# A change to a kernel

A Trainium2 kernel in Tile for eight cores. Each change is traced through the code before it is run; then its result is given, and at the end why.

## The inputs

From the reference program:

~~~python
kernel_name = 'mk_conv_preact_d2_conv_nchw192_r2_d7508c'
~~~

The reference program's inputs, by name, type and shape, before any split over the cores:

~~~text
x: bfloat16 [8, 96, 48, 48]
L0_conv_in_proj_w: bfloat16 [384, 96]
L0_conv_conv_w: bfloat16 [192, 1, 3, 3]
L0_conv_conv_b: bfloat16 [192]
L0_conv_x_proj_w: bfloat16 [4, 44, 192]
L0_conv_dt_w: bfloat16 [4, 192, 12]
L0_conv_dt_b: bfloat16 [4, 192]
L0_conv_A_logs: bfloat16 [768, 16]
L0_conv_Ds: bfloat16 [768]
L0_conv_ln_w: bfloat16 [192]
L0_conv_ln_b: bfloat16 [192]
L0_conv_out_proj_w: bfloat16 [96, 192]
L1_conv_w_qkv: bfloat16 [288, 96]
L1_conv_w_dw: bfloat16 [288, 1, 3, 3]
L1_conv_w_proj: bfloat16 [96, 96]
~~~

## The kernel

This version passes the check below. Parts that the changes do not touch are left out, as marked.

~~~python
import numpy as np
import ml_dtypes
import concourse.bass as bass
from concourse import mybir
from concourse.kernels.custom_comms import mesh
BF = mybir.dt.bfloat16
F32 = mybir.dt.float32
ALU = mybir.AluOpType
AF = mybir.ActivationFunctionType
AX = mybir.AxisListType
NB = 8
C = 96
DI = 192
H = 48
W = 48
L = H * W
TS = L // 8
OWN = DI // 8
HD = 12
SCALE = HD ** -0.5
GROUPS = [list(range(8))]
ALL8 = ("core_a", "core_b", "hbm")
KBASE = {0: 0, 2: 24, 1: 64, 3: 88}
POOL_HC = (3, 6, 9)
DEBT = 3.0
AT0 = 12.6
QK_LIMIT = 12.0
AT1 = 23.0
def input_shard_spec():
    return {
        "L0_conv_dt_w": (None, ALL8, None),
        "L0_conv_dt_b": (None, ALL8),
    }
def _tables():
    bf = ml_dtypes.bfloat16
    mask = np.zeros((8, 96, 2), np.float32)
    mask[1:, :, 0] = 1.0
    mask[:7, :, 1] = 1.0
    sel = np.zeros((128, 3, 32), np.float32)
    for p in range(128):
        for g in range(3):
            sel[p, g, 8 * g + p // 16] = 1.0
    gavg = np.zeros((96, 96), np.float32)
    for a in range(96):
        for b in range(96):
            if a // 3 == b // 3:
                gavg[a, b] = 1.0 / 3.0
    nb = np.zeros((128, 128), np.float32)
    for p in range(128):
        for q in range(128):
            if p // 32 == q // 32 and p % 32 < 24 and q % 32 < 24 and (p % 32) // 12 == (q % 32) // 12:
                nb[p, q] = 1.0
    cen = np.zeros((96, 2, 2, 96), np.float32)
    for a in range(2):
        for o in range(2):
            cen[:, a, o, :] = -1.0 / DI
            if a == o:
                cen[:, a, o, :] += np.eye(96)
    seln = np.zeros((8, 96), np.float32)
    for h in range(8):
        seln[h, 12 * h:12 * h + 12] = 1.0
    return dict(mask=mask, sel=sel.astype(bf), gavg=gavg,
                nb=nb.astype(bf), cen=cen, seln=seln.astype(bf),
                ident=np.eye(128, dtype=np.float32).astype(bf))
def kernel(tc, ins, outs):
    nc = tc.nc
    out = outs[0]
    x = ins["x"]
    pid = nc.partition_id()
    tab = {k: nc.inline_tensor(v, name="tab_" + k) for k, v in _tables().items()}
    with (
        tc.sbuf_pool(name="wts", bufs=1) as wp,
        tc.sbuf_pool(name="big", bufs=1) as bp,
        tc.tile_pool(name="dram", bufs=2, space=bass.MemoryType.DRAM) as dp,
        tc.psum_pool(name="ps", bufs=1) as pp,
    ):
        def work():
            return pp.tile([128, 512], F32, name="wk", tag="wk", bufs=2)
        TMP = {"xpd": "Br", "inw": "Cr", "cen": "dr", "xpB": "ur", "opw": "h", "wpr": "h"}
        NBUF = {"Br": 2, "Cr": 2, "dr": 2, "ur": 2, "h": 3}
        def setup_tile(name, shape, dt):
            if name in TMP:
                return bp.tile(shape, dt, name=name, tag=TMP[name], bufs=NBUF[TMP[name]])
            return wp.tile(shape, dt, name=name)
        def load(name, shape, src, dt=BF, eng=None):
            t = setup_tile(name, shape, dt)
            (eng or nc.sync).dma_start(out=t[:], in_=src)
            return t
        xo = bp.tile([96, L], BF, name="xo", tag="xxall", bufs=2)
# ... lines 90 to 103 left out
        dtb16 = wp.tile([128, 1], BF, name="dtb16")
# ... lines 105 to 107 left out
        al16 = wp.tile([128, 4, 3], BF, name="al16")
# ... lines 109 to 111 left out
        ds16 = wp.tile([96, 2, 4], BF, name="ds16")
# ... lines 113 to 119 left out
        wq = wp.tile([64, 96], BF, name="wq")
        dwq = wp.tile([64, 9], BF, name="dwq")
# ... lines 122 to 126 left out
        wpr = load("wpr", [96, 96], ins["L1_conv_w_proj"][:, :], eng=nc.gpsimd)
        nb = load("nb", [128, 128], tab["nb"][:, :])
        cen = load("cen", [96, 2, 2, 96], tab["cen"][:, :, :, :], F32)
        cenb = wp.tile([96, 2, 2, 96], BF, name="cenb")
        nc.vector.tensor_copy(cenb[:], cen[:])
        seln = load("seln", [8, 96], tab["seln"][:, :])
        def const(name, val, p=128):
            t = wp.tile([p, 1], F32, name=name)
            nc.vector.memset(t[:], val)
            return t
# ... lines 137 to 139 left out
        ones96 = wp.tile([96, 96], BF, name="ones96")
        nc.vector.memset(ones96[:], 1.0)
        def gn_coeffs(mv, ab, tagp):
            e2 = bp.tile([96, 2], F32, name="gne", tag="gne", bufs=2)
            nc.vector.tensor_mul(e2[:, 1:2], mv[:, 0:1], mv[:, 0:1])
            nc.vector.tensor_add(e2[:, 1:2], e2[:, 1:2], mv[:, 1:2])
            nc.vector.tensor_copy(e2[:, 0:1], mv[:, 0:1])
            ps = work()
            nc.tensor.matmul(ps[0:96, 0:2], gavg[:], e2[:], start=True, stop=True)
            g = bp.tile([96, 4], F32, name="gng", tag="gng", bufs=2)
# ... lines 150 to 156 left out
        st = bp.tile([96, 5, 6], F32, name="st1")
        for i in range(5):
            nc.vector.bn_stats(st[:, i, :], xo[:, 512 * i:min(512 * i + 512, L)])
        mv1 = bp.tile([96, 2], F32, name="mv1")
        nc.vector.bn_aggr(mv1[:], st[:])
        ab1 = bp.tile([96, 2], F32, name="ab1")
        gn_coeffs(mv1, ab1, "x")
        abg = wp.tile([96, 8, 2], F32, name="abg")
        mesh.tile_mesh_allgather_device(tc, abg[:], ab1[:], "R P F -> S P R F", replica_groups=GROUPS, stream="y")
        abm = wp.tile([96, 2, 8, 2], F32, name="abm")
        for e in range(2):
            nc.vector.tensor_scalar_mul(abm[:, e, :, :], abg[:], mask[:, 0, e:e + 1])
        W1T = wp.tile([96, 9, 2, 96], BF, name="W1T")
        t9 = bp.tile([96, 2, 9, 96], BF, name="t9", tag="xxall", bufs=2)
# ... lines 171 to 174 left out
        def transposes(dst2d, srcs, copy_eng):
            n = len(srcs)
            for i0 in range(0, n, 8):
                m = min(8, n - i0)
                ps = pp.tile([128, 8, 128], BF, name="tp", tag="wk", bufs=2)
                wmax = 0
                for j in range(m):
                    s = srcs[i0 + j]
                    r, cc = s.shape[0], s.shape[1]
                    wmax = r
                    nc.tensor.transpose(ps[0:cc, j, 0:r], s, ident[0:r, 0:r])
                copy_eng(dst2d[:, i0 * wmax:(i0 + m) * wmax].rearrange("p (m r) -> p m r", m=m), ps[0:96, 0:m, 0:wmax])
        def acopy(o, i):
            nc.scalar.activation(o, i, AF.Copy)
        def vcopy(o, i):
            nc.vector.tensor_copy(o, i)
        transposes(W1T[:].rearrange("p t a o -> p (t a o)"), [t9[:, a, t, :] for t in range(9) for a in range(2)], acopy)
        WzT = wp.tile([96, 2, 96], BF, name="WzT")
        transposes(WzT[:].rearrange("p a o -> p (a o)"), [inw[:, 2 + a, :] for a in range(2)], vcopy)
        cb = wp.tile([96, 2], F32, name="cb")
        nc.vector.tensor_copy(cb[:], cb16[:])
        WBC = wp.tile([96, 2, 128], BF, name="WBC")
        transposes(WBC[:].rearrange("p a o -> p (a o)"), [xpB[:, 96 * a:96 * a + 96] for a in range(2)], vcopy)
        Wdt = wp.tile([96, 2, 2, 64], BF, name="Wdt")
        nc.vector.memset(Wdt[:], 0.0)
        psd = work()
        for a in range(2):
            for o in range(2):
# ... lines 203 to 207 left out
        dtb = wp.tile([128, 1], F32, name="dtb")
        nc.vector.tensor_copy(dtb[:], dtb16[:])
        Acol = wp.tile([128, 4, 3], F32, name="Acol")
        nc.scalar.activation(Acol[:], al16[:], AF.Exp)
        nc.vector.tensor_scalar_mul(Acol[:], Acol[:], -1.0)
        dsum = wp.tile([96, 2], F32, name="dsum")
        nc.vector.tensor_reduce(dsum[:], ds16[:], axis=AX.X, op=ALU.add)
        cend = wp.tile([96, 2, 2, 96], BF, name="cend")
        for a in range(2):
            nc.vector.tensor_scalar_mul(cend[:, a, :, :], cen[:, a, :, :], dsum[:, a:a + 1])
        lnw = wp.tile([96, 2], F32, name="lnw")
        lnb = wp.tile([96, 2], F32, name="lnb")
        nc.vector.tensor_copy(lnw[:], lnw16[:])
        nc.vector.tensor_copy(lnb[:], lnb16[:])
        WoT = wp.tile([96, 2, 96], BF, name="WoT")
        transposes(WoT[:].rearrange("p a o -> p (a o)"), [opw[:, 96 * a:96 * a + 96] for a in range(2)], vcopy)
        WqT = wp.tile([96, 9, 64], BF, name="WqT")
        t9q = bp.tile([64, 9, 96], BF, name="t9q", tag="xxall", bufs=2)
# ... lines 226 to 228 left out
        WpT = wp.tile([96, 96], BF, name="WpT")
        transposes(WpT[:], [wpr[:]], vcopy)
        xnp = [wp.tile([96, 8, 52], BF, name=f"xnp{i}") for i in range(2)]
        pad2 = [wp.tile([96, 50, 52], BF, name=f"pad2{i}") for i in range(1)]
        vaug = [wp.tile([128, 18, 32], BF, name=f"vaug{i}") for i in range(2)]
        nc.gpsimd.memset(pad2[0][:], 0.0)
        qq1 = wp.tile([64, L], BF, name="qq")
        kk1 = wp.tile([64, L], BF, name="kk")
# ... lines 237 to 243 left out
        def at(t, fn, *args):
            units.append((t, len(units), fn, args))
        S = [dict() for _ in range(NB)]
        for b in range(NB):
            S[b]["qkd"] = dp.tile([128, 576], BF, name=f"qkd{b}", bufs=1)
            S[b]["vd"] = dp.tile([128, 576], BF, name=f"vd{b}", bufs=1)
            S[b]["xd"] = dp.tile([2, 96, 8, 288], BF, name=f"xd{b}", bufs=1)
            S[b]["bcd"] = dp.tile([128, L], BF, name=f"bcd{b}", bufs=1)
            S[b]["deld"] = dp.tile([128, L], BF, name=f"deld{b}", bufs=1)
            S[b]["zxd"] = dp.tile([96, 4, 288], BF, name=f"zxd{b}", bufs=1)
            S[b]["x1d"] = dp.tile([96, 288], F32, name=f"x1d{b}", bufs=1)
        chk = {}
        acc = wp.tile([128, 576], BF, name="acc")
        accm = wp.tile([128, 1], BF, name="accm")
        chk1 = wp.tile([1, 1], F32, name="chk1")
        chk8 = wp.tile([1, 8, 1], F32, name="chk8")
        chkm = wp.tile([1, 1], F32, name="chkm")
        flag = wp.tile([1, 1], mybir.dt.int32, name="flag")
        nc.gpsimd.memset(acc[:], 0.0)
        def stage1_ld(b):
            t = bp.tile([96, 8, 48], BF, name="xs", tag="xs", bufs=2)
            S[b]["xs"] = t
            nc.sync.dma_start(out=t[:, 1:7, :], in_=xr[:, b, bass.ds(pid * 6, 6), :])
            nc.sync.dma_start(out=t[:, 0:1, :], in_=xr[:, b, bass.ds((pid * 6 + 47) % 48, 1), :])
            nc.sync.dma_start(out=t[:, 7:8, :], in_=xr[:, b, bass.ds((pid * 6 + 6) % 48, 1), :])
        def stage1_x(b):
            xp, xs = xnp[b % 2], S[b]["xs"]
            nc.vector.tensor_scalar(xp[:, 1:7, 2:50], xs[:, 1:7, :], abg[:, b, 0:1], abg[:, b, 1:2], ALU.mult, ALU.add)
            nc.vector.tensor_scalar(xp[:, 0, 2:50], xs[:, 0, :], abm[:, 0, b, 0:1], abm[:, 0, b, 1:2], ALU.mult, ALU.add)
            nc.vector.tensor_scalar(xp[:, 7, 2:50], xs[:, 7, :], abm[:, 1, b, 0:1], abm[:, 1, b, 1:2], ALU.mult, ALU.add)
        def mid_xr(b):
            t = bp.tile([96, 288], BF, name="xres", tag="xres", bufs=1)
            S[b]["xres"] = t
            zxr = bp.tile([96, 4, 288], BF, name="zxr", tag="zxr", bufs=1)
            S[b]["xxs"], S[b]["z1"] = zxr[:, 0:2, :], zxr[:, 2:4, :]
            nc.sync.dma_start(out=zxr[:], in_=S[b]["zxd"][:])
            nc.sync.dma_start(out=t[:].rearrange("p (h w) -> p h w", w=48), in_=xr[:, b, bass.ds(pid * 6, 6), :])
        def stage1_cv(b, a, tts):
            D = S[b]
            if tts[0] == 0:
                D["cv", a] = s_tile() if b in (2, 4, 6) else work()
            for t in tts:
                dy, dx = t // 3, t % 3
                nc.tensor.matmul(D["cv", a][0:96, 0:288], W1T[:, t, a, :], xnp[b % 2][:, dy:dy + 6, 1 + dx:49 + dx], start=t == 0, stop=t == 8)
        def stage1(b):
            D = S[b]
            xp = xnp[b % 2]
            zx = bp.tile([96, 4, 288], BF, name="zx", tag="zx", bufs=2)
            D["zx"] = zx
            xxs, z1 = zx[:, 0:2, :], zx[:, 2:4, :]
            for a in range(2):
                nc.scalar.activation(xxs[:, a, :], D["cv", a][0:96, 0:288], AF.Gelu, bias=cb[:, a:a + 1])
            for a in range(2):
                ps = prep_ps(b)
                nc.tensor.matmul(ps[0:96, 0:288], WzT[:, a, :], xp[:, 1:7, 2:50], start=True, stop=True)
                nc.scalar.activation(z1[:, a, :], ps[0:96, 0:288], AF.Gelu)
        def stage1_st(b):
            nc.sync.dma_start(out=S[b]["zxd"][:], in_=S[b]["zx"][:])
        def prep_ps(b):
            return work() if b < 1 else s_tile()
        def stage1_cc(b):
            D = S[b]
            xxall = bp.tile([96, 8, 576], BF, name="xxall", tag="xxall", bufs=2)
            mesh.tile_mesh_allgather_device(tc, xxall[:], D["zx"][:, 0:2, :].rearrange("p a f -> p (a f)"), "R P F -> S P R F", replica_groups=GROUPS, stream="y")
            D["xxall"] = xxall
        def prep_mm(b, lo, hi, c):
            xxall = S[b]["xxall"]
            whv = xxall[:].rearrange("p t (a h w) -> p a w t h", a=2, h=6)
            ps = prep_ps(b)
            for a in range(2):
                nc.tensor.matmul(ps[0:64, 0:288], lo(a), xxall[:, c, 288 * a:288 * a + 288], start=a == 0, stop=a == 1)
                nc.tensor.matmul(ps[64:128, 0:288], hi(a), whv[:, a, 6 * c:6 * c + 6], start=a == 0, stop=a == 1)
            return ps
        def prep_delta(b, c):
            if c == 0:
                S[b]["delta"] = bp.tile([128, L], BF, name="delta", tag="delta", bufs=2)
            ps = prep_mm(b, lambda a: Wdt[:, a, 0, :], lambda a: Wdt[:, a, 1, :], c)
            nc.scalar.activation(S[b]["delta"][:, 288 * c:288 * c + 288], ps[:, 0:288], AF.Softplus, bias=dtb[:])
        def delta_st(b):
            nc.sync.dma_start(out=S[b]["deld"][:], in_=S[b]["delta"][:])
        def delta_ld(b):
            S[b]["delta"] = bp.tile([128, L], BF, name="deltar", tag="delta", bufs=2)
            nc.sync.dma_start(out=S[b]["delta"][:], in_=S[b]["deld"][:])
        def prep_xd(b):
            D = S[b]
            for a in range(2):
                nc.sync.dma_start(out=D["xd"][a], in_=D["xxall"][:, :, 288 * a:288 * a + 288])
        def prep_ul(b):
            D = S[b]
            D["ut"] = bp.tile([128, L], BF, name="ut", tag="ut", bufs=1)
            D["du"] = bp.tile([128, L], BF, name="du", tag="du", bufs=2)
            src = D["xd"][:].rearrange("a c t f -> (a c) (t f)")[bass.ds(pid * OWN, OWN), :]
            for k in range(4):
                nc.sync.dma_start(out=D["ut"][KBASE[k]:KBASE[k] + OWN, :], in_=src)
        def prep_du0(b):
            D = S[b]
            nc.vector.tensor_tensor(D["du"][0:48, :], D["delta"][0:48, :], D["ut"][0:48, :], ALU.mult)
        def prep_du1(b):
            D = S[b]
            nc.gpsimd.tensor_tensor(D["du"][64:112, :].rearrange("p (w h) -> p w h", w=48), D["delta"][64:112, :].rearrange("p (w h) -> p w h", w=48),
                                    D["ut"][64:112, :].rearrange("p (h w) -> p w h", w=48), ALU.mult)
        def prep_ubm(b, n):
            S[b]["ub", n] = prep_mm(b, lambda a: WBC[:, a, 0:64], lambda a: WBC[:, a, 64:128], n)
        def prep_ube(b, c):
            D = S[b]
            ps = D["ub", c]
            if c % 2 == 0:
                D["bcs"] = bp.tile([128, 576], BF, name="bcs", tag="bcs", bufs=2)
            nc.scalar.activation(D["bcs"][:, 288 * (c % 2):288 * (c % 2) + 288], ps[:, 0:288], AF.Copy)
            if c % 2 == 1:
                nc.sync.dma_start(out=D["bcd"][:, 288 * c - 288:288 * c + 288], in_=D["bcs"][:])
        BCOFF = {0: 0, 2: 32, 1: 64, 3: 96}
        ORD = (0, 2, 1, 3)
        def ymm(b, c, lhsT, rhs, first, last):
            g = c % 4
            nc.tensor.matmul(S[b]["y"][32 * g:32 * g + 32, c // 4, 0:288], lhsT, rhs, start=first, stop=last, tile_position=(0, 32 * g))
        def scan_load(b, i):
            D = S[b]
            k, g = ORD[i // 3], i % 3
            if g == 0:
                o = BCOFF[k]
                D["B", k] = bp.tile([128, L], BF, name="Br", tag="Br", bufs=2)
                D["C", k] = bp.tile([128, L], BF, name="Cr", tag="Cr", bufs=2)
# ... lines 367 to 369 left out
            D["dr", i] = bp.tile([128, L], BF, name="dr", tag="dr", bufs=2)
            D["ur", i] = bp.tile([128, L], BF, name="ur", tag="ur", bufs=2)
            nc.sync.dma_start(out=D["dr", i][:], in_=D["delta" if b == 0 else "deld"][r0:r0 + 8, :].unsqueeze(1).to_broadcast([8, 16, L]))
            nc.sync.dma_start(out=D["ur", i][:], in_=D["du"][r0:r0 + 8, :].unsqueeze(1).to_broadcast([8, 16, L]))
        def scan_pre(b, i):
            D = S[b]
            k, g = ORD[i // 3], i % 3
            D["dA", i] = bp.tile([128, L], F32, name="dA", tag="dA", bufs=3)
            nc.scalar.activation(D["dA", i][:], D["dr", i][:], AF.Exp, scale=Acol[:, k, g:g + 1])
            D["dB", i] = bp.tile([128, L], BF, name="dB", tag="dB", bufs=3)
            nc.gpsimd.tensor_tensor(D["dB", i][:], D["ur", i][:], D["B", k][:], ALU.mult)
        def scan_tile(b, i):
            D = S[b]
            k, g = ORD[i // 3], i % 3
            dA, dB = D["dA", i], D["dB", i]
            h = bp.tile([128, L], BF, name="h", tag="h", bufs=3)
            if k < 2:
                nc.vector.tensor_tensor_scan(h[:], dA[:], dB[:], 0.0, ALU.mult, ALU.add)
            else:
                nc.vector.tensor_tensor_scan(h[:, ::-1], dA[:, ::-1], dB[:, ::-1], 0.0, ALU.mult, ALU.add)
            D["h", i] = h
        def scan_hc(b, i):
            D = S[b]
            k, g = ORD[i // 3], i % 3
            h = D["h", i]
            eng = nc.gpsimd if i in POOL_HC else nc.vector
            eng.tensor_tensor(h[:], h[:], D["C", k][:], ALU.mult)
        def scan_y(b, i):
            D = S[b]
            k, g = ORD[i // 3], i % 3
            h = D["h", i]
            if i == 0:
                D["y"] = pp.tile([128, 2, 512], F32, name="y", tag="y", bufs=1)
            hv = h[:].rearrange("p (w h) -> p h w", w=48)
            for c in range(8):
                rhs = h[:, 288 * c:288 * c + 288] if k % 2 == 0 else hv[:, 6 * c:6 * c + 6, :]
                ymm(b, c, sel[:, g, :], rhs, i == 0, i == 11)
        def out_y(b):
            ysb = bp.tile([128, 2, 288], BF, name="ysb", tag="ysb", bufs=1)
            nc.vector.tensor_copy(ysb[:], S[b]["y"][:, :, 0:288])
            yd = dp.tile([8, OWN, 288], BF, name="yd")
            S[b]["yd"] = yd
            for a in range(4):
                nc.sync.dma_start(out=yd[:].rearrange("(e a) d f -> a d e f", a=4)[a], in_=ysb[32 * a:32 * a + 24, :, :])
        def out_cc(b):
            yr = dp.tile([8, OWN, 288], BF, name="yr")
            S[b]["yr"] = yr
            mesh.tile_mesh_alltoall_device(tc, yr[:].flatten(), S[b]["yd"][:].flatten(), "R (S c) -> S (R c)", replica_groups=GROUPS, stream="y")
        def mid_in(b):
            yin = bp.tile([96, 2, 288], BF, name="yin", tag="yin", bufs=1)
            nc.sync.dma_start(out=yin[:], in_=S[b]["yr"][:].rearrange("(a s) p f -> (s p) a f", a=2))
            S[b]["yin"] = yin
        def mid_cen(b):
            D = S[b]
            D["cy"] = bp.tile([96, 2, 288], BF, name="cy", tag="cy", bufs=1)
            D["csq"] = bp.tile([96, 2, 288], BF, name="csq", tag="csq", bufs=1)
            D["pc"] = []
            for o in range(2):
                ps = work()
                for a in range(2):
                    nc.tensor.matmul(ps[0:96, 0:288], cend[:, a, o, :], D["xxs"][:, a, :], start=a == 0, stop=False)
                for a in range(2):
                    nc.tensor.matmul(ps[0:96, 0:288], cenb[:, a, o, :], D["yin"][:, a, :], start=False, stop=a == 1)
                D["pc"].append(ps)
        def mid_csq(b):
            D = S[b]
            for o in range(2):
                nc.scalar.activation(D["csq"][:, o, :], D["pc"][o][0:96, 0:288], AF.Square)
        def mid_cy(b):
            D = S[b]
            for o in range(2):
                nc.vector.tensor_copy(D["cy"][:, o, :], D["pc"][o][0:96, 0:288])
        def mid_var(b):
            D = S[b]
            D["pv"] = ps = work()
            for a in range(2):
                nc.tensor.matmul(ps[0:96, 0:288], ones96[:], D["csq"][:, a, :], start=a == 0, stop=a == 1)
        def mid_rst(b):
            D = S[b]
            ps = D["pv"]
            var = bp.tile([96, 288], F32, name="var", tag="var", bufs=1)
            nc.scalar.activation(var[:], ps[0:96, 0:288], AF.Ln, scale=1.0 / DI, bias=eps5[0:96, :])
            D["rst"] = bp.tile([96, 288], BF, name="rst", tag="rst", bufs=1)
            nc.scalar.activation(D["rst"][:], var[:], AF.Exp, scale=-0.5)
        def mid_lt(b):
            D = S[b]
            t = bp.tile([96, 2, 288], BF, name="lt", tag="csq", bufs=1)
            D["lt"] = t
            nc.vector.tensor_tensor(t[:], D["cy"][:], D["rst"][:].unsqueeze(1).to_broadcast([96, 2, 288]), ALU.mult)
            for a in range(2):
                nc.vector.tensor_scalar(t[:, a, :], t[:, a, :], lnw[:, a:a + 1], lnb[:, a:a + 1], ALU.mult, ALU.add)
            nc.vector.tensor_mul(t[:], t[:], D["z1"])
        def mid_op(b):
            D = S[b]
            D["po"] = work()
            for a in range(2):
                nc.tensor.matmul(D["po"][0:96, 0:288], WoT[:, a, :], D["lt"][:, a, :], start=a == 0, stop=a == 1)
        def mid_x1(b):
            D = S[b]
            x1 = bp.tile([96, 288], F32, name="x1", tag="x1", bufs=2)
            D["x1"] = x1
            nc.vector.tensor_tensor(x1[:], D["po"][0:96, 0:288], D["xres"][:], ALU.add)
            x1b = bp.tile([96, 300], BF, name="x1b", tag="x1b", bufs=1)
            D["x1b"] = x1b
            nc.vector.tensor_copy(x1b[:, 0:288], x1[:])
            st1b = bp.tile([96, 6], F32, name="st1b", tag="st1b", bufs=1)
            nc.vector.bn_stats(st1b[:], x1[:])
            nc.vector.tensor_copy(x1b[:, 288:294], st1b[:])
            nc.vector.tensor_tensor(x1b[:, 294:300], st1b[:], x1b[:, 288:294], ALU.subtract)
        def mid_cc(b):
            D = S[b]
            D["x1all"] = bp.tile([96, 8, 300], BF, name="x1all", tag="oall", bufs=1)
            mesh.tile_mesh_allgather_device(tc, D["x1all"][:], D["x1b"][:], "R P F -> S P R F", replica_groups=GROUPS, stream="y")
        def mid_st(b):
            D = S[b]
            x1all = D["x1all"]
            mv = bp.tile([96, 2], F32, name="mv", tag="mv", bufs=1)
            st2 = bp.tile([96, 8, 6], F32, name="st2", tag="st2", bufs=1)
            nc.vector.tensor_tensor(st2[:], x1all[:, :, 288:294], x1all[:, :, 294:300], ALU.add)
            nc.vector.bn_aggr(mv[:], st2[:])
            e2 = bp.tile([96, 2], F32, name="gne", tag="gne", bufs=2)
            nc.vector.tensor_copy(e2[:, 0:1], mv[:, 0:1])
            nc.vector.scalar_tensor_tensor(e2[:, 1:2], mv[:, 0:1], mv[:, 0:1], mv[:, 1:2], ALU.mult, ALU.add)
            D["pg"] = work()
            nc.tensor.matmul(D["pg"][0:96, 0:2], gavg[:], e2[:], start=True, stop=True)
        def mid_gl(b):
            D = S[b]
            g = bp.tile([96, 4], F32, name="gng", tag="gng", bufs=2)
            ab = bp.tile([96, 2], F32, name="ab2", tag="ab2", bufs=2)
            D["ab"] = ab
            pg = D["pg"]
            nc.scalar.activation(g[:, 0:1], pg[0:96, 0:1], AF.Square)
            nc.scalar.activation(g[:, 1:2], g[:, 0:1], AF.Identity, bias=eps5[0:96, :], scale=-1.0)
            nc.scalar.activation(g[:, 2:3], pg[0:96, 1:2], AF.Ln, bias=g[:, 1:2])
            nc.scalar.activation(ab[:, 0:1], g[:, 2:3], AF.Exp, scale=-0.5)
        def mid_pad(b):
            D = S[b]
            ab = D["ab"]
            nc.vector.scalar_tensor_tensor(ab[:, 1:2], D["pg"][0:96, 0:1], -1.0, ab[:, 0:1], ALU.mult, ALU.mult)
            nc.vector.tensor_scalar(
                pad2[0][:, 1:49, 2:50].rearrange("p (t h) w -> p t h w", t=8),
                D["x1all"][:, :, 0:288].rearrange("p t (h w) -> p t h w", h=6),
                ab[:, 0:1], ab[:, 1:2], ALU.mult, ALU.add)
        def mid_conv(b, hh, o, tts):
            D = S[b]
            key = ("qkr", "vr")[o]
            if hh == 0 and tts[0] == 0:
                D[key] = bp.tile([128, 576], BF, name=key, tag=key, bufs=1)
            if tts[0] == 0:
                D["pcv", o, hh] = work()
            ps = D["pcv", o, hh]
            for tt in tts:
# ... lines 522 to 526 left out
        def mid_cve(b, hh, o):
            D = S[b]
            key = ("qkr", "vr")[o]
            nc.scalar.activation(D[key][:, 288 * hh:288 * hh + 288], D["pcv", o, hh][:, 0:288], AF.Copy)
            if o == 0:
                if hh == 0:
                    D["sq"] = bp.tile([128, 576], BF, name="sq", tag="sq", bufs=1)
                nc.scalar.activation(D["sq"][:, 288 * hh:288 * hh + 288], D["pcv", o, hh][:, 0:288], AF.Square)
        def mid_nb(b):
            D = S[b]
            D["pn"] = []
            for hh in range(2):
                ps = work()
                nc.tensor.matmul(ps[:, 0:288], nb[:], D["sq"][:, 288 * hh:288 * hh + 288], start=True, stop=True)
                D["pn"].append(ps)
        def mid_max(b):
            D = S[b]
            ss = bp.tile([128, 576], F32, name="ss", tag="ss", bufs=1)
            for hh in range(2):
                nc.vector.tensor_scalar_max(ss[:, 288 * hh:288 * hh + 288], D["pn"][hh][:, 0:288], 1e-24)
            nc.scalar.activation(ss[:], ss[:], AF.Ln, scale=float(2 ** 20))
            D["rs"] = bp.tile([128, 576], BF, name="rs", tag="rs", bufs=1)
            nc.scalar.activation(D["rs"][:], ss[:], AF.Exp, scale=-0.5, bias=ln20[:])
        def mid_qkn(b):
            D = S[b]
            qkn = bp.tile([128, 576], BF, name="qkn", tag="sq", bufs=1)
            nc.vector.tensor_mul(qkn[:], D["qkr"][:], D["rs"][:])
            D["qkn"] = qkn
            nc.sync.dma_start(out=D["qkd"][:], in_=qkn[:])
            nc.sync.dma_start(out=D["vd"][:], in_=D["vr"][:])
            nc.sync.dma_start(out=D["x1d"][:], in_=D["x1"][:])
        def mid_chk(b):
            t = bp.tile([128, 576], BF, name="qks", tag="rs", bufs=1)
            nc.gpsimd.tensor_tensor(t[:], S[b]["qkn"][:], S[b]["qkn"][:], ALU.mult)
            nc.gpsimd.tensor_tensor(acc[:], acc[:], t[:], ALU.add)
        def chk_red():
            nc.vector.tensor_reduce(accm[:], acc[:], axis=AX.X, op=ALU.max)
        def chk_tr():
            chk["pt"] = pp.tile([128, 8, 128], BF, name="tp", tag="wk", bufs=2)
            nc.tensor.transpose(chk["pt"][0:1, 0, :], accm[:], ident[:])
        def chk_loc():
            nc.vector.tensor_reduce(chk1[:], chk["pt"][0:1, 0, :], axis=AX.X, op=ALU.max)
        def chk_cc():
            mesh.tile_mesh_allgather_device(tc, chk8[:], chk1[:], "R P F -> S P R F", replica_groups=GROUPS, stream="y")
        def chk_flag():
            nc.vector.tensor_reduce(chkm[:], chk8[:].rearrange("p r f -> p (r f)"), axis=AX.X, op=ALU.max)
            nc.vector.tensor_scalar(flag[:], chkm[:], QK_LIMIT, None, ALU.is_gt)
        def qk_alt():
            S[7]["qq"] = bp.tile([64, L], BF, name="qq2", tag="Br", bufs=2)
            S[7]["kk"] = bp.tile([64, L], BF, name="kk2", tag="Cr", bufs=2)
            nc.gpsimd.memset(S[7]["qq"][:], -1.0)
            nc.gpsimd.memset(S[7]["kk"][:], 1.0)
        def QK(b):
            return (S[7]["qq"], S[7]["kk"]) if b == 7 and "redo" not in S[7] else (qq1, kk1)
        def mid_ld(b):
            qq, kk = QK(b)
            qkv4 = S[b]["qkd"][:].rearrange("(g c) f -> c g f", g=4)
            for r in (0, 32):
                nc.sync.dma_start(out=kk[r:r + 12, 0:2048].rearrange("p (g f) -> p g f", g=4), in_=qkv4[12:24, :, 0:512])
                nc.sync.dma_start(out=qq[r:r + 12, :].rearrange("p (g f) -> p g f", g=4), in_=qkv4[0:12, :, :])
                nc.sync.dma_start(out=kk[r:r + 12, 2048:2304].rearrange("p (g f) -> p g f", g=4), in_=qkv4[12:24, :, 512:576])
        def mid_vt(b):
            D = S[b]
            vr = D["vr"]
            psv = pp.tile([128, 5, 4, 32], BF, name="psv", tag="s" if b < 6 else "wk", bufs=3 if b < 6 else 2)
            D["psv"] = psv
            for i in range(4):
                nc.tensor.transpose(psv[:, i, :, :].rearrange("p g c -> p (g c)"), vr[:, 128 * i:128 * i + 128], ident[:])
            nc.tensor.transpose(psv[0:64, 4, :, :].rearrange("p g c -> p (g c)"), vr[:, 512:576], ident[:])
            nc.tensor.transpose(psv[64:128, 4, :, :].rearrange("p g c -> p (g c)"), vr[:, 512:576], ident[:])
        def mid_va(b):
            D = S[b]
            psv, va = D["psv"], vaug[b % 2]
            nc.vector.tensor_copy(va[:, 0:16, 0:12].rearrange("p (g i) c -> p g i c", i=4), psv[:, 0:4, :, 0:12].rearrange("p i g c -> p g i c"))
            for e in range(2):
                nc.vector.tensor_copy(va[64 * e:64 * e + 64, 16:18, 0:12], psv[64 * e:64 * e + 64, 4, e::2, 0:12])
            D["va"] = va
        def s_mm(b, s, r, mt, q0, w, o=0):
            qq, kk = QK(b)
            nc.tensor.matmul(s[:, o:o + w], kk[32 * r:32 * r + 13, 128 * mt:128 * mt + 128], qq[32 * r:32 * r + 13, q0:q0 + w],
                             start=True, stop=True, tile_position=(32 * r, 0))
        def s_exp(s):
            e = bp.tile([128, 512], BF, name="e", tag="e", bufs=4)
            nc.scalar.activation(e[:], s[:], AF.Exp, scale=SCALE)
            return e
        def s_tile():
            return pp.tile([128, 512], F32, name="s", tag="s", bufs=3)
        PAIRS = [(0, mt, c) for mt in range(18) for c in (0, 2)] + [(1, m0, 0) for m0 in range(0, 18, 4)]
        def attn_s(b, j, r):
            kind, m0, c0 = PAIRS[j]
            if kind == 0:
                s = s_tile()
                s_mm(b, s, r, m0, 512 * (c0 + r), 512)
            else:
                if m0 + 2 * r >= 18:
                    return
                s = s_tile()
                for i in range(2):
                    s_mm(b, s, r, m0 + 2 * r + i, 2048, 256, 256 * i)
            S[b]["s", j, r] = s
        def attn_e(b, j, r):
            if ("s", j, r) in S[b]:
                S[b]["e", j, r] = s_exp(S[b]["s", j, r])
        def attn_av(b, j):
            D = S[b]
            kind, m0, c0 = PAIRS[j]
            if j == 0:
                D["avd"] = dp.tile([13, L], BF, name="avd")
            if m0 == 0 and c0 == 0:
                D["av"] = pp.tile([128, 512], F32, name="av", tag="av", bufs=1)
            av, va = D["av"], D["va"]
            for r in range(2):
                if ("e", j, r) not in D:
                    continue
                e = D["e", j, r]
                if kind == 0:
                    c = c0 + r
                    for g in range(4):
                        nc.tensor.matmul(av[32 * g:32 * g + 32, 128 * c:128 * c + 128], va[:, m0, :], e[:, 128 * g:128 * g + 128],
                                         start=m0 == 0 and c == 0, stop=m0 == 17 and c == 3, tile_position=(0, 32 * g))
                else:
                    for i in range(2):
                        m = m0 + 2 * r + i
                        for g in range(4):
                            nc.tensor.matmul(av[32 * g:32 * g + 32, 0:64], va[:, m, :], e[:, 256 * i + 64 * g:256 * i + 64 * g + 64],
                                             start=m == 0, stop=m == 17, tile_position=(0, 32 * g))
        def attn_out(b, kind):
            D = S[b]
            avs = bp.tile([128, 512], BF, name="avs", tag="avs", bufs=2)
            w = (512, 64)[kind]
            nc.scalar.activation(avs[:, 0:w], D["av"][:, 0:w], AF.Copy)
            for g in range(4):
                if kind == 0:
                    nc.sync.dma_start(out=D["avd"][:, 0:2048].rearrange("p (c g f) -> p g c f", c=4, g=4)[:, g],
                                      in_=avs[32 * g:32 * g + 13, :].rearrange("p (c f) -> p c f", c=4))
                else:
                    nc.sync.dma_start(out=D["avd"][:, 2048 + 64 * g:2112 + 64 * g], in_=avs[32 * g:32 * g + 13, 0:64])
        def fin_cc(b):
            D = S[b]
            D["avr"] = dp.tile([104, 288], BF, name="avr")
            mesh.tile_mesh_alltoall_device(tc, D["avr"][:], D["avd"][:], "R p (S f) -> S (R p) f", replica_groups=GROUPS, stream="a")
        def fin_in(b):
            D = S[b]
            D["ai"] = bp.tile([96, 288], BF, name="ai", tag="ai", bufs=1)
            D["den"] = bp.tile([8, 288], BF, name="den", tag="den", bufs=1)
            av3 = D["avr"][:].rearrange("(r p) f -> r p f", r=8)
            nc.sync.dma_start(out=D["den"][:], in_=av3[:, 12, :])
            nc.sync.dma_start(out=D["ai"][:], in_=av3[:, 0:12, :])
        def fin_rd(b):
            D = S[b]
            rd = bp.tile([8, 288], F32, name="rd", tag="var", bufs=1)
            nc.scalar.activation(rd[:], D["den"][:], AF.Ln)
            rdb = bp.tile([8, 288], BF, name="rdb", tag="rdb", bufs=1)
            nc.scalar.activation(rdb[:], rd[:], AF.Exp, scale=-1.0)
            D["pf"] = work()
            nc.tensor.matmul(D["pf"][0:96, 0:288], seln[:], rdb[:], start=True, stop=True)
        def fin_ao(b):
            D = S[b]
            D["ao"] = bp.tile([96, 288], BF, name="ao", tag="ao", bufs=1)
            nc.vector.tensor_tensor(D["ao"][:], D["ai"][:], D["pf"][0:96, 0:288], ALU.mult)
        def fin_pr(b):
            D = S[b]
            D["pp"] = work()
            nc.tensor.matmul(D["pp"][0:96, 0:288], WpT[:], D["ao"][:], start=True, stop=True)
        def fin_ob(b):
            D = S[b]
            D["ob"] = bp.tile([96, 288], BF, name="ob", tag="ob", bufs=1)
            nc.vector.tensor_tensor(D["ob"][:], D["pp"][0:96, 0:288], D["x1"][:], ALU.add)
        def fin_og(b):
            D = S[b]
            D["oall"] = bp.tile([96, 8, 288], BF, name="oall", tag="oall", bufs=1)
            mesh.tile_mesh_allgather_device(tc, D["oall"][:], D["ob"][:], "R P F -> S P R F", replica_groups=GROUPS, stream="a")
        def fin_st(b):
            nc.sync.dma_start(out=out[b, :, :, :].rearrange("c h w -> c (h w)"), in_=S[b]["oall"][:].rearrange("p t f -> p (t f)"))
        def nle():
            nc.scalar.preload_act_table_set("natural_log_exp_and_others")
        UB = (1.3, 1.6, 1.9, 2.2, 2.5, 4.4, 4.7, 5.4)
        MP = (
            dict(cen=3.2, csq=3.35, cy=4.05, var=4.1, rst=4.3, lt=4.92, op=5.1, x1=5.72, cc=5.9, st=6.72, gl=7.1, pad=8.05, conv=8.1,
                 nb=9.95, max=10.72, vt=10.9, va=12.05, qkn=11.72, ld=11.8, rd=25.5, ao=26.05, pr=26.1, ob=26.92, og=27.0, fs=27.5),
            dict(cen=3.2, csq=3.35, cy=3.92, var=4.1, rst=4.3, lt=4.92, op=5.1, x1=5.72, cc=5.9, st=6.72, g=6.92, gl=7.1, pad=7.72, conv=7.9,
                 nb=9.4, max=9.92, vt=10.5, va=11.72, qkn=10.72, ld=11.5, rd=24.6, ao=25.72, pr=25.8, ob=26.72, og=26.8, fs=27.3),
            dict(cen=2.6, csq=2.7, cy=2.9, var=3.1, rst=3.2, lt=3.72, op=3.85, x1=3.92, cc=4.1, st=4.72, gl=4.95, pad=5.72, conv=5.9,
                 nb=7.55, max=7.92, vt=8.0, va=8.72, qkn=8.72, ld=8.8, rd=24.6, ao=25.72, pr=25.8, ob=26.72, og=26.8, fs=27.3),
        )
        def attn_times(b):
            m = 12.0 * b + 12.0
            a0, a1 = m + A0[b], m + A1[b]
            load = [(a0 + 0.01, DEBT if b < 6 else 0.0)]
            for q in range(NB):
                t = 12.0 * q
                load += [(t + 12 + p, w) for p, w in ((3.35, 0.6), (4.3, 0.75), (7.15, 0.3), (8.35, 0.3), (8.75, 0.3), (9.15, 0.3), (9.55, 0.3), (9.72, 1.25), (24.6, 0.7))]
                load += [(t + i - 2.0, 2.1) for i in range(12)]
                load += [(t + 12 + MP[(q >= 5) + (q >= 6)]["conv"] + 0.4 * i, 1.2) for i in range(4)]
            load = sorted(x for x in load if a0 < x[0] <= a1)
            n = len(PAIRS)
            total = sum(w for p, w in load) + n * 0.97
            rate = total / (a1 - a0)
            res, used, j = [], 0.0, 0
            steps = 440
            for i in range(steps):
                ph = a0 + (a1 - a0) * (i + 1) / steps
                while j < len(load) and load[j][0] <= ph:
                    used += load[j][1]
                    j += 1
                if len(res) < n and used + 0.97 <= rate * (ph - a0) + 0.5:
                    res.append(ph)
                    used += 0.97
            while len(res) < n:
                res.append(a1)
            return res
        GT = (-0.7, 3.4, 7.4, 11.4)
        A0 = [AT0] * NB
        A1 = [AT1] * NB
        A0[5] = 12.1
        A1[5] = 20.8
        A0[6] = 9.5
        A1[6] = 21.5
        A0[7] = 9.8
        A1[7] = 21.0
        for b in range(NB):
            t = 12.0 * b
            if b < 2:
                at(t - 29.0, stage1_ld, b)
                at(t - 27.08, stage1_x, b)
                g = t - 24.7
            else:
                g = GT[b // 2 - 1] + 0.04 * (b % 2)
                at(g - 3.8, stage1_ld, b)
                at(g - 2.9, stage1_x, b)
            for a in range(2):
                for q in range(3):
                    at(g - (0.6 if b % 2 or b < 2 else 1.0) + 0.2 * a + 0.06 * q, stage1_cv, b, a, (3 * q, 3 * q + 1, 3 * q + 2))
            at(g, stage1, b)
            at(g + 0.02, stage1_cc, b)
            at(g + 1.0, stage1_st, b)
            if b == 0:
                dt, xt, ut, un, ud = -12.65, -23.0, t - 11.8, UB, 0.0
            elif b == 1:
                dt, xt, ut, un, ud = GT[0] + 0.1, -11.0, -1.0, [-1.9 + 0.12 * n for n in range(8)], -2.0
            else:
                dt, xt = GT[b // 2] + 0.1 + 0.01 * (b % 2), g + 2.2 + 0.3 * (b % 2)
                ut, un, ud = t - 11.8, [g + 2.25 + 0.86 * (b % 2) + 0.11 * n for n in range(8)], 0.0
            for c in range(8):
                at(dt, prep_delta, b, c)
            if b == 0 or b % 2:
                at(dt + 0.01, nle)
            at(dt + 0.3, delta_st, b)
            at(xt, prep_xd, b)
            if b >= 2:
                at(t - 11.5, delta_ld, b)
            at(ut, prep_ul, b)
            for n in range(8):
                u = un[n] if b else t - 12.0 + un[n]
                at(u - (0.2 if b == 0 else 0.12), prep_ubm, b, n)
                at(u, prep_ube, b, n)
            at(t - 12 + 2.9 + ud, prep_du0, b)
            at(t - 12 + 5.02 + 2 * ud, prep_du1, b)
            for i in range(12):
                at(t + i - 3, scan_load, b, i)
                at(t + i - 2, scan_pre, b, i)
                at(t + i, scan_tile, b, i)
                at(t + i + 0.75, scan_hc, b, i)
                at(t + i + (1.6 if i in POOL_HC else 1.05), scan_y, b, i)
            m = t + 12.0
            if b == 7:
                at(m + 2.0, qk_alt)
            at(m + 0.9, out_y, b)
            at(m + 1.6, out_cc, b)
            at(m + 1.9, mid_in, b)
            at(m + 1.0, mid_xr, b)
            P = MP[(b >= 5) + (b >= 6)]
            at(m + P["cen"], mid_cen, b)
            at(m + P["csq"], mid_csq, b)
            at(m + P["cy"], mid_cy, b)
            at(m + P["var"], mid_var, b)
            at(m + P["rst"], mid_rst, b)
            at(m + P["lt"], mid_lt, b)
            at(m + P["op"], mid_op, b)
            at(m + P["x1"], mid_x1, b)
            at(m + P["cc"], mid_cc, b)
            at(m + P["st"], mid_st, b)
            at(m + P["gl"], mid_gl, b)
            at(m + P["pad"], mid_pad, b)
            for n, (o, hh) in enumerate(((0, 0), (0, 1), (1, 0), (1, 1))):
                for q in range(3):
                    at(m + P["conv"] + 0.4 * n + 0.12 * q, mid_conv, b, hh, o, (3 * q, 3 * q + 1, 3 * q + 2))
                at(m + P["conv"] + 0.4 * n + 0.45, mid_cve, b, hh, o)
            at(m + P["nb"], mid_nb, b)
            at(m + P["max"], mid_max, b)
            at(m + P["vt"], mid_vt, b)
            at(m + P["qkn"], mid_qkn, b)
            at(m + P["va"], mid_va, b)
            at(m + P["qkn"] + 0.5, mid_chk, b)
            at(m + (P["ld"] if b < 7 else 8.8), mid_ld, b)
            if b == 7:
                at(m + 9.3, chk_red)
                at(m + 9.35, chk_tr)
                at(m + 9.5, chk_loc)
                at(m + 9.6, chk_cc)
                at(m + 14.0, chk_flag)
            times = attn_times(b)
            at(times[0] - 0.2, attn_s, b, 0, 0)
            at(times[0] - 0.2, attn_s, b, 0, 1)
            for j, tt in enumerate(times):
                for r in range(2):
                    if j + 1 < len(PAIRS):
                        at(tt, attn_s, b, j + 1, r)
                    at(tt, attn_e, b, j, r)
                at(tt, attn_av, b, j)
                if j in (35, len(PAIRS) - 1):
                    at(tt, attn_out, b, int(j > 35))
            at(m + A1[b] + 0.35, fin_cc, b)
            at(m + A1[b] + 0.6, fin_in, b)
            at(m + P["rd"], fin_rd, b)
            at(m + P["ao"], fin_ao, b)
            at(m + P["pr"], fin_pr, b)
            at(m + P["ob"], fin_ob, b)
            at(m + P["og"], fin_og, b)
            at(m + P["fs"], fin_st, b)
        def redo(b):
            D = S[b]
            D["redo"] = True
            for key in [k for k in D if isinstance(k, tuple) and k[0] in ("s", "e")]:
                del D[key]
            vr = bp.tile([128, 576], BF, name="vr", tag="vr", bufs=1)
            D["vr"] = vr
            nc.sync.dma_start(out=vr[:], in_=D["vd"][:])
            x1 = bp.tile([96, 288], F32, name="x1", tag="x1", bufs=2)
            D["x1"] = x1
            nc.sync.dma_start(out=x1[:], in_=D["x1d"][:])
            mid_ld(b)
            mid_vt(b)
            mid_va(b)
            red = bp.tile([128, 18, 5], F32, name="red", tag="var", bufs=1)
            for n in range(18):
                for c in range(5):
                    ps, w = work(), (512 if c < 4 else 256)
                    nc.tensor.matmul(ps[:, 0:w], qq1[0:12, 128 * n:128 * n + 128], kk1[0:12, 512 * c:512 * c + w], start=True, stop=True)
                    nc.vector.tensor_reduce(red[:, n, c:c + 1], ps[:, 0:w], axis=AX.X, op=ALU.max)
            rmax = bp.tile([128, 18], F32, name="rmax", tag="rst", bufs=1)
            nc.vector.tensor_reduce(rmax[:], red[:], axis=AX.X, op=ALU.max)
            nmax = bp.tile([128, 18], BF, name="nmax", tag="cy", bufs=1)
            nc.vector.tensor_scalar_mul(nmax[:], rmax[:], -1.0)
            pst = pp.tile([128, 8, 128], BF, name="tp", tag="wk", bufs=2)
            nc.tensor.transpose(pst[0:18, 0, :], nmax[:], ident[:])
            nmt = bp.tile([18, 128], BF, name="nmt", tag="csq", bufs=1)
            nc.vector.tensor_copy(nmt[:], pst[0:18, 0, :])
            md = dp.tile([18, 128], BF, name="md")
            nc.sync.dma_start(out=md[:], in_=nmt[:])
            for r in (12, 44):
                nc.sync.dma_start(out=qq1[r:r + 1, :], in_=md[:].rearrange("n p -> (n p)").unsqueeze(0))
            for j in range(len(PAIRS)):
                for r in range(2):
                    attn_s(b, j, r)
                    attn_e(b, j, r)
                attn_av(b, j)
                if j in (35, len(PAIRS) - 1):
                    attn_out(b, int(j > 35))
            for f in (fin_cc, fin_in, fin_rd, fin_ao, fin_pr, fin_ob, fin_og, fin_st):
                f(b)
        ET = mybir.EngineType
        with tc.manual_schedule(engines={ET.PE, ET.Activation, ET.DVE, ET.Pool, ET.SP}):
            for t, _, fn, args in sorted(units, key=lambda u: (u[0], u[1])):
                fn(*args)
        with tc.If(nc.values_load(flag[0:1, 0:1], min_val=0, max_val=1) > 0):
            for b in range(NB):
                redo(b)
~~~

## The check

Each version is built for the chip and then run in the instruction-level simulator with its race detector on. The run must end, and the outputs must be finite and agree with the reference within bounds. A version can fail by a data race, a semaphore race, a deadlock, NaN or inf, wrong values, a read of memory that it has not written, or a refusal by the build. The simulator fills memory that was never written with NaN and refuses most reads of bytes that still belong to an earlier tile. Tile gives a tile its slot at its first write; tiles of one tag take their slots in the order in which the code first writes them, while other ready work may be reordered; a deadlock over slots is found when the kernel is built.

## Change 1, to the kernel above

~~~diff
--- before.py
+++ after.py
@@ -23,9 +23,9 @@
 KBASE = {0: 0, 2: 24, 1: 64, 3: 88}
 POOL_HC = (3, 6, 9)
 DEBT = 3.0
-AT0 = 12.6
+AT0 = 13.6
 QK_LIMIT = 12.0
-AT1 = 23.0
+AT1 = 24.0
 def input_shard_spec():
     return {
         "L0_conv_dt_w": (None, ALL8, None),
@@ -678,7 +678,7 @@
             nc.scalar.activation(rd[:], D["den"][:], AF.Ln)
             rdb = bp.tile([8, 288], BF, name="rdb", tag="rdb", bufs=1)
             nc.scalar.activation(rdb[:], rd[:], AF.Exp, scale=-1.0)
-            D["pf"] = work()
+            D["pf"] = s_tile() if b < 5 else work()
             nc.tensor.matmul(D["pf"][0:96, 0:288], seln[:], rdb[:], start=True, stop=True)
         def fin_ao(b):
             D = S[b]
@@ -686,7 +686,7 @@
             nc.vector.tensor_tensor(D["ao"][:], D["ai"][:], D["pf"][0:96, 0:288], ALU.mult)
         def fin_pr(b):
             D = S[b]
-            D["pp"] = work()
+            D["pp"] = s_tile() if b < 5 else work()
             nc.tensor.matmul(D["pp"][0:96, 0:288], WpT[:], D["ao"][:], start=True, stop=True)
         def fin_ob(b):
             D = S[b]
@@ -702,8 +702,8 @@
             nc.scalar.preload_act_table_set("natural_log_exp_and_others")
         UB = (1.3, 1.6, 1.9, 2.2, 2.5, 4.4, 4.7, 5.4)
         MP = (
-            dict(cen=3.2, csq=3.35, cy=4.05, var=4.1, rst=4.3, lt=4.92, op=5.1, x1=5.72, cc=5.9, st=6.72, gl=7.1, pad=8.05, conv=8.1,
-                 nb=9.95, max=10.72, vt=10.9, va=12.05, qkn=11.72, ld=11.8, rd=25.5, ao=26.05, pr=26.1, ob=26.92, og=27.0, fs=27.5),
+            dict(cen=3.2, csq=3.35, cy=4.05, var=4.1, rst=4.3, lt=5.72, op=5.85, x1=6.72, cc=6.9, st=7.72, gl=7.9, pad=8.92, conv=9.0,
+                 nb=10.95, max=11.72, vt=11.9, va=13.05, qkn=12.92, ld=13.0, rd=26.6, ao=27.72, pr=27.75, ob=28.92, og=29.0, fs=29.5),
             dict(cen=3.2, csq=3.35, cy=3.92, var=4.1, rst=4.3, lt=4.92, op=5.1, x1=5.72, cc=5.9, st=6.72, g=6.92, gl=7.1, pad=7.72, conv=7.9,
                  nb=9.4, max=9.92, vt=10.5, va=11.72, qkn=10.72, ld=11.5, rd=24.6, ao=25.72, pr=25.8, ob=26.72, og=26.8, fs=27.3),
             dict(cen=2.6, csq=2.7, cy=2.9, var=3.1, rst=3.2, lt=3.72, op=3.85, x1=3.92, cc=4.1, st=4.72, gl=4.95, pad=5.72, conv=5.9,
@@ -735,9 +735,10 @@
             while len(res) < n:
                 res.append(a1)
             return res
-        GT = (-0.7, 3.4, 7.4, 11.4)
+        GT = (0.6, 5.3, 10.3, 15.3)
         A0 = [AT0] * NB
         A1 = [AT1] * NB
+        A1[4] = 23.3
         A0[5] = 12.1
         A1[5] = 20.8
         A0[6] = 9.5
@@ -752,21 +753,21 @@
                 g = t - 24.7
             else:
                 g = GT[b // 2 - 1] + 0.04 * (b % 2)
-                at(g - 3.8, stage1_ld, b)
+                at(g - 5.5, stage1_ld, b)
                 at(g - 2.9, stage1_x, b)
             for a in range(2):
                 for q in range(3):
                     at(g - (0.6 if b % 2 or b < 2 else 1.0) + 0.2 * a + 0.06 * q, stage1_cv, b, a, (3 * q, 3 * q + 1, 3 * q + 2))
             at(g, stage1, b)
-            at(g + 0.02, stage1_cc, b)
+            at(g + (0.02 if b < 2 else 1.8), stage1_cc, b)
             at(g + 1.0, stage1_st, b)
             if b == 0:
                 dt, xt, ut, un, ud = -12.65, -23.0, t - 11.8, UB, 0.0
             elif b == 1:
-                dt, xt, ut, un, ud = GT[0] + 0.1, -11.0, -1.0, [-1.9 + 0.12 * n for n in range(8)], -2.0
+                dt, xt, ut, un, ud = GT[0] + 0.1, -11.0, -1.0, [0.85 + 0.12 * n for n in range(8)], 0.0
             else:
-                dt, xt = GT[b // 2] + 0.1 + 0.01 * (b % 2), g + 2.2 + 0.3 * (b % 2)
-                ut, un, ud = t - 11.8, [g + 2.25 + 0.86 * (b % 2) + 0.11 * n for n in range(8)], 0.0
+                dt, xt = GT[b // 2] + 0.1 + 0.01 * (b % 2), g + 3.1 + 0.3 * (b % 2)
+                ut, un, ud = t - 11.8, [g + 3.1 + 0.86 * (b % 2) + 0.11 * n for n in range(8)], 0.0
             for c in range(8):
                 at(dt, prep_delta, b, c)
             if b == 0 or b % 2:
@@ -781,7 +782,7 @@
                 at(u - (0.2 if b == 0 else 0.12), prep_ubm, b, n)
                 at(u, prep_ube, b, n)
             at(t - 12 + 2.9 + ud, prep_du0, b)
-            at(t - 12 + 5.02 + 2 * ud, prep_du1, b)
+            at(t - 12 + (4.02 if b == 1 else 5.02), prep_du1, b)
             for i in range(12):
                 at(t + i - 3, scan_load, b, i)
                 at(t + i - 2, scan_pre, b, i)
~~~

### Trace

1. Hunks, in the diff's order.
 - `AT0`/`AT1`: attention for b = 0..4 moves one unit later (13.6 to 24.0 after m). Touches tags `s`, `e`, `av`, and `qq1`/`kk1`.
 - `fin_rd`, `fin_pr`: `pf` and `pp` move from tag `wk` (2 bufs) to tag `s` (3 bufs) for b < 5.
 - `MP[0]`: later times for b = 0..4, from `lt` to `fs`. Touches `x1`, `oall`, `wk`, `sq`, `rs`, `qkd`.
 - `GT`, `A1[4]`: later prep for b >= 2; attention of b = 4 ends at 23.3.
 - `stage1_ld`, `stage1_cc`: `xs` loads earlier, the gather into `xxall` later.
 - b = 1: `un`, `ud` and `prep_du1` move. b >= 2: `xt` and `un` move.

2. Framework. Units run in sorted time under `tc.manual_schedule(engines={ET.PE, ET.Activation, ET.DVE, ET.Pool, ET.SP})`, so the order of emission on each engine is the order of the times. Here m = 12b + 12. A first write that needs a slot whose last reader comes later in the list is the place to look, above all when both are on one engine.

3. `pf`/`pp` in tag `s`. For b = 0: `pf` at 12 + 26.6 = 38.6, read by `fin_ao` at 39.72; `pp` at 39.75, read by `fin_ob` at 40.92. Attention of b = 1 is live from 37.6. Could three slots run out? Two attention tiles plus one `pf` make three. The next `attn_s` waits for `attn_e(b, j, 0)`, which needs only an already issued matmul. `pp` can follow `pf`, whose reader precedes it. `psv` occupies a slot from m + 11.9 to m + 13.05, which for m = 24 is 35.9 to 37.05, outside this window. The last trip, b = 4, has `pf` at 86.6 and `pp` at 87.75 beside attention of b = 5 (84.1 to 92.8), with the same count. The shape [96, 288] F32 fits one bank. This closes.

4. `xxall`, two slots. Gathers: b = 2 at 0.6 + 1.8 = 2.4, b = 3 at 2.44. The last readers of b = 1 are `prep_delta` at 0.7 and `prep_ubm` up to 0.85 + 0.84 − 0.12 = 1.57, so b = 3 finds it finished. Middle trip: b = 4 at 7.1, where b = 2 is last read by `prep_delta` at 5.4; b = 5 at 7.14, where b = 3 is last read at 5.41. Last: b = 6 and 7 at 12.1 and 12.14, against 10.4 and 10.41. `zx` of b = 2 is read by the gather at 2.4 and replaced at 5.3. Both tags are clean.

5. `delta`, two slots. `delta(0)` is read by `scan_load(0, 11)` at 8.0. `delta(1)` is written at 0.7 and last read by `prep_du1` at 4.02. `delta(2)` at 5.4 takes that slot; `delta(3)` at 5.41 must wait for `delta_st(2)` at 5.7. Does the SP queue hold anything in between that needs later ACT work? Scan loads fall on integers, `prep_ube(3, 7)` is at 5.37, `stage1_ld(6)` at 4.8 and `stage1_st(4)` at 6.3. Nothing falls inside, so the store can run and free the slot.

6. `s` during prep. `stage1_cv(4)` holds two slots from 4.3 and 4.5 until `stage1(4)` at 5.3, while `prep_ubm(3, n)` runs at 4.48 + 0.11n. `prep_ubm(3, 1)` at 4.59 needs the slot that `prep_ube(3, 0)` frees at 4.60, and that copy waits only on work already issued. Slots come from a free pool, so the third one circulates.

7. b = 1: `prep_ul` at −1.0, `delta(1)` at 0.7, `prep_du0` at 2.9, `prep_du1` at 4.02, `scan_load(1, 0)` at 9. Every producer precedes its reader. `xs` for b = 2 loads at −4.9 and is read at −2.3.

8. `MP[0]` for b = 0..4 on the attention side: `qkn` 12.92 stores `qkd`, `ld` 13.0 loads it, `va` 13.05, first `attn_s` after 13.4. The previous image's attention ends at 12.0 relative to this m, so `qq1`/`kk1` are free by then. For b = 5, `ld` at 11.5 follows the end of b = 4 at 23.3 − 12 = 11.3. Good order throughout.

9. `x1`, two slots. `x1 = bp.tile([96, 288], F32, name="x1", tag="x1", bufs=2)` is first written in `mid_x1` by `nc.vector.tensor_tensor(x1[:], ...)` and last read in `fin_ob` by `nc.vector.tensor_tensor(D["ob"][:], D["pp"][0:96, 0:288], D["x1"][:], ALU.add)`. Does the reader of b always precede the writer of b + 2?
 - b = 0: `ob` at 12 + 28.92 = 40.92; `x1(2)` at 36 + 6.72 = 42.72. Yes.
 - b = 2: 64.92 against 66.72. Yes.
 - b = 3: 76.92 against `x1(5)` at 72 + 5.72 = 77.72. Yes.
 - b = 4: `P = MP[(b >= 5) + (b >= 6)]` picks `MP[0]`, so `ob` is at 60 + 28.92 = 88.92. b = 6 picks `MP[2]` with `x1=3.92`, so `x1(6)` is written at 84 + 3.92 = 87.92. No: the writer comes first.

10. Can another slot serve `x1(6)`? `x1(5)` is held until `fin_ob(5)` at 72 + 26.72 = 98.72, and `x1(4)` until 88.92. Both slots are occupied at 87.92. Both the blocked write and the read that would release it are on VectorE, and the read is emitted later. The manual schedule over DVE keeps the emitted order, so `fin_ob(4)` cannot pass the blocked `mid_x1(6)`. Before the change `ob` was 26.92, giving 86.92 < 87.92, so the cycle is new.

11. Remaining place: `oall`, one slot. `oall(4)` at 89.0 now comes after `x1all(6)` at 88.1, whose last reader `mid_pad(6)` is at 89.72. This is a forward wait as well, but across engines, and it lies after the VectorE stop. It need not be settled. `mid_conv`, `scan_load` and `gn_coeffs` are partly left out; none of their hidden lines bears on the `x1` count.

12. Forecast. The first certain fault is the slot cycle on tag `x1`: `mid_x1(6)` waits for `fin_ob(4)`, which stands behind it on the same engine. It does not depend on timing, and slot deadlocks are detected at build time, so the version should stop there as a deadlock. The one escape would be a schedule that lifts `fin_ob(4)` ahead of the blocked write, which the manual schedule over DVE argues against.

Verdict before the run: it deadlocks (chance of passing: 4 in 100).

### Result

The version deadlocked.

~~~text
concourse.bass_interp.DeadlockException: Deadlock detected!
Tile x1_9211 (needed by I-9212, InstTensorTensor from kernel.py::471) is waiting for a slot of tag 'x1' (without tag= or offset=, a tile's tag is its name) of pool 'big' (bufs=2); all of that tag's slots are held by x1_6803, x1_7984.
If the tiles on a line above must be live at the same time, raise bufs= for their tag or give some of them another tag.
Core 0, ins I-9214, InstTensorCopy from kernel.py::474 deadlocked waiting for instruction I-9212, InstTensorTensor from kernel.py::471 to complete in instruction I-9214
Core 0, ins I-9216, InstBNStats from kernel.py::476 deadlocked waiting for instruction I-9212, InstTensorTensor from kernel.py::471 to complete in instruction I-9216
Core 0, ins I-9216, InstBNStats from kernel.py::476 deadlocked waiting for instruction I-9214, InstTensorCopy from kernel.py::474 to start in instruction I-9216
Core 0, ins I-9217, InstTensorCopy from kernel.py::477 deadlocked waiting for instruction I-9216, InstBNStats from kernel.py::476 to complete in instruction I-9217
Core 0, ins I-9218, InstTensorTensor from kernel.py::478 deadlocked waiting for instruction I-9216, InstBNStats from kernel.py::476 to complete in instruction I-9218
Core 0, ins I-9218, InstTensorTensor from kernel.py::478 deadlocked waiting for instruction I-9217, InstTensorCopy from kernel.py::477 to complete in instruction I-9218
Core 0, ins I-9220, InstTensorScalarPtr from kernel.py::389 deadlocked waiting for instruction I-9218, InstTensorTensor from kernel.py::478 to start in instruction I-9220
Core 0, ins I-9234, InstRemoteDMABroadcastHostgenTriggerAnt from custom_comms/mesh.py::144 deadlocked waiting for instruction I-9214, InstTensorCopy from kernel.py::474 to complete in instruction I-9234
Core 0, ins I-9234, InstRemoteDMABroadcastHostgenTriggerAnt from custom_comms/mesh.py::144 deadlocked waiting for instruction I-9218, InstTensorTensor from kernel.py::478 to complete in instruction I-9234
[cut]
~~~

## Trying a fix

Steps 9 and 10 found it: `x1_9211` is image 6's tile, and the holders `x1_6803` and `x1_7984` are those of images 4 and 5. VectorE I-9212 at 87.92 stands ahead of `fin_ob(4)` at 88.92, set off by `ob=28.92`. The message is cut. Image 4 needs an earlier tail.

~~~diff
--- before.py
+++ after.py
@@ -798,4 +798,6 @@
             at(m + 1.0, mid_xr, b)
             P = MP[(b >= 5) + (b >= 6)]
+            if b == 4:
+                P = dict(P, rd=25.1, ao=26.22, pr=26.25, ob=27.42, og=27.5, fs=28.0)
             at(m + P["cen"], mid_cen, b)
             at(m + P["csq"], mid_csq, b)
~~~

`fin_ob(4)` moves to 87.42, ahead of `mid_x1(6)` at 87.92. The gather and store of `oall(4)` move to 87.5 and 88.0, ahead of `x1all(6)` at 88.1, which removes the wait of step 11. `fin_rd(4)` at 85.1 still follows `fin_in(4)` at 83.9. Its `s` tiles come after `mid_va(5)` at 83.72 and leave two slots for attention. No tile count or space grows. A second fault hidden in the moved preparation times remains the main risk. Chance of passing: 85 in 100.

The patched version passed the check.

The run bears out the cause and shows no second fault; the patched version was not run on a chip. The patch cures the fault by putting image 4's last read of `x1` before image 6's write, with no extra slot. It gives up the later tail for image 4 alone: `ob` is at 27.42 instead of 28.92, and `fin_rd(4)` follows `fin_in(4)` by 1.2 units instead of 2.7. The earlier `oall(4)` times were not tested alone.

## Why change 1 failed

The deciding rule, that a slot is reused only after its holder's readers, comes from Tile's behaviour and the message; the order of the two VectorE instructions comes from the printed times. Before the change, `fin_ob(4)` at 86.92 preceded `mid_x1(6)` at 87.92, a margin of 1.0 that `ob=28.92` exceeded by moving the read 2.0 later.

On a chip. The build stops while the instructions are being ordered, so no program exists and nothing reaches a chip.

The trace in hindsight. Steps 9 and 10 decided it, and their times recount correctly.

Step 8 holds for the range it states: the first `attn_s` is emitted at `times[0] - 0.2` with `times[0]` above 13.6, and for b = 1..4 the previous image's attention ends at 24.0 − 12 = 12.0.

The patched version puts `oall(4)` at 87.5, before `x1all(6)` at 88.1, so the order that raised step 11's `oall` doubt no longer occurs there.

To carry over. When a timetable for some images of a manually scheduled pipeline is shifted, compare each tile's last read with the first write of the tile `bufs` tiles later in the same tag (for `x1`, with one tile per image, `bufs` images later), especially where the images take different timetables, as b = 4 and b = 6 do here.
